# A change to a kernel

A Trainium2 kernel in Tile for eight cores. Each change is traced through the code before it is run; then its result is given, and at the end why.

## The inputs

From the reference program:

~~~python
kernel_name = 'mk_perceiver_d1_seqx_r2_18a80c'
~~~

The reference program's inputs, by name, type and shape, before any split over the cores:

~~~text
x: bfloat16 [4, 128, 512]
ctx_768: bfloat16 [4, 2048, 384]
L0_xattn_Wq: bfloat16 [512, 512]
L0_xattn_bq: bfloat16 [512]
L0_xattn_Wk: bfloat16 [384, 512]
L0_xattn_bk: bfloat16 [512]
L0_xattn_Wv: bfloat16 [384, 512]
L0_xattn_bv: bfloat16 [512]
L0_attn_W_dq: bfloat16 [512, 128]
L0_attn_W_uq: bfloat16 [128, 512]
L0_attn_q_ln_g: bfloat16 [128]
L0_attn_q_ln_b: bfloat16 [128]
L0_attn_W_dkv: bfloat16 [512, 128]
L0_attn_W_ukv: bfloat16 [128, 1024]
L0_attn_kv_ln_g: bfloat16 [128]
L0_attn_kv_ln_b: bfloat16 [128]
L0_attn_W_o: bfloat16 [512, 512]
L0_ffn_gate_w: bfloat16 [16, 512]
L0_ffn_bias_e: bfloat16 [16]
L0_ffn_up_w: bfloat16 [16, 256, 512]
L0_ffn_down_w: bfloat16 [16, 512, 256]
L0_ffn_shared_up: bfloat16 [1024, 512]
L0_ffn_shared_down: bfloat16 [512, 1024]
~~~

## The kernel

This version passes the check below.

~~~python
import concourse.bass as bass
from concourse import mybir
from concourse.replica_groups import get_hbm_peer
BF = mybir.dt.bfloat16
F32 = mybir.dt.float32
ALU = mybir.AluOpType
ACTF = mybir.ActivationFunctionType
AX = mybir.AxisListType
GROUPS = [list(range(8))]
EPS = 1e-5
NEG = -1.0e30
ALL = ("core_a", "core_b", "hbm")
PAIR = ("core_a", "core_b")
def input_shard_spec():
    return {
        "x": (PAIR, None, None),
        "ctx_768": (PAIR, "hbm", None),
        "L0_ffn_up_w": (ALL, None, None),
        "L0_ffn_down_w": (ALL, None, None),
        "L0_ffn_shared_up": (ALL, None),
        "L0_ffn_shared_down": (None, ALL),
    }
def kernel(tc, ins, outs):
    nc = tc.nc
    with (
        tc.sbuf_pool(name="wt", bufs=1) as wt,
        tc.sbuf_pool(name="wk", bufs=1) as wk,
        tc.psum_pool(name="ps", bufs=1) as ps,
    ):
        mlp = wt.tile([128, 3], F32, name="mlp")
        oTp = wt.tile([128, 3, 128], BF, name="oTp")
        every = [wt.tile([128, 8, 128], BF, name=f"every{h}") for h in range(2)]
        cwr = nc.dram_tensor("cwr", (2, 8, 64), BF, kind="Internal").ap()
        a2 = [wt.tile([128, 512], BF, name=f"a2{c}") for c in range(4)]
        fin = wt.tile([64, 8, 512], BF, name="fin")
        fin2 = wt.tile([16, 8, 512], BF, name="fin2")
        shared = [mlp[:], oTp[:], every[0][:], every[1][:], cwr[:, :, :], a2[0][:], a2[1][:], a2[2][:], a2[3][:], fin[:], fin2[:]]
        with (
            tc.collective(replica_groups=GROUPS, shared_outs=shared, sems=16) as cc,
            tc.manual_schedule(),
        ):
            _body(tc, nc, ins, outs[0], wt, wk, ps, cc, mlp, oTp, every, cwr, a2, fin, fin2)
def _body(tc, nc, ins, out, wt, wk, ps, cc, mlp, oTp, every, cwr, a2, fin, fin2):
    V, S, T, P, SP = nc.vector, nc.scalar, nc.tensor, nc.gpsimd, nc.sync
    def tp(shape, dt=BF):
        return ps.tile(shape, dt, name="tp", tag="tp", bufs=2)
    def pw(shape, dt=BF):
        return ps.tile(shape, dt, name="pw", tag="pw", bufs=2)
    def mm(shape, dt=F32):
        return ps.tile(shape, dt, name="mm", tag="mm", bufs=4)
    def sb(shape, dt, name):
        return wk.tile(shape, dt, name=name, tag=name, bufs=1)
    warm = wt.tile([128, 512], BF, name="warm")
    V.memset(warm[:], 0.0)
    def dummy(ap, n, w=512):
        for _ in range(n):
            T.matmul(ap, warm[:, 0:128], warm[:, 0:w], start=True, stop=True)
    mh = wt.tile([128, 2], F32, name="mh")
    V.memset(mh[:], -0.5)
    jnk = wt.tile([128, 2], F32, name="jnk")
    S.activation(jnk[:], mh[:], ACTF.Exp)
    dm = pw([128, 512], F32)
    dummy(dm[:], 7)
    ident = wt.tile([128, 128], BF, name="ident")
    P.memset(ident[:], 0.0)
    P.affine_select(out=ident[:], in_=ident[:], compare_op=ALU.not_equal, fill=1.0, base=0,
                    pattern=[[-1, 128]], channel_multiplier=1)
    onesr = wt.tile([1, 128], BF, name="onesr")
    P.memset(onesr[:], 1.0)
    ones1 = wt.tile([128, 128], BF, name="ones1")
    P.memset(ones1[:], 1.0)
    onesm = wt.tile([128, 128], BF, name="onesm")
    P.memset(onesm[:], 1.0 / 512.0)
    bqr = wt.tile([4, 128], BF, name="bqr")
    S.dma_start(out=bqr[:], in_=ins["L0_xattn_bq"][:].rearrange("(a p) -> a p", a=4))
    isel = wt.tile([128, 8, 64], BF, name="isel")
    pid = V.partition_id()
    half = pid % 2
    V.tensor_copy(isel[:, 0, :], ident[:, bass.ds(half * 64, 64)])
    S.copy(isel[:, 1, :], isel[:, 0, :])
    S.copy(isel[:, 2:4, :], isel[:, 0:2, :])
    S.copy(isel[:, 4:8, :], isel[:, 0:4, :])
    def load(name, shape, src, eng=SP):
        t = wt.tile(shape, BF, name=name)
        eng.dma_start(out=t[:], in_=src)
        return t
    cp = "(c p) h -> p c h"
    xb = load("xb", [128, 512], ins["x"][0])
    wkn = load("wkn", [128, 3, 512], ins["L0_xattn_Wk"][:, :].rearrange(cp, p=128))
    wq = load("wq", [128, 4, 512], ins["L0_xattn_Wq"][:, :].rearrange(cp, p=128))
    cv = ins["ctx_768"][0].rearrange("(j c p) d -> p j c d", p=128, c=2)
    ctxn = [load(f"ctxn{j}", [128, 2, 384], cv[:, j]) for j in range(4)]
    wv = load("wv", [128, 3, 512], ins["L0_xattn_Wv"][:, :].rearrange(cp, p=128))
    rows = wt.tile([1, 528], BF, name="rows")
    SP.dma_start(out=rows[:, 0:512], in_=ins["L0_xattn_bv"][:].rearrange("(a p) -> a p", a=1))
    wd = wt.tile([128, 4, 256], BF, name="wd")
    SP.dma_start(out=wd[:, :, 0:128], in_=ins["L0_attn_W_dq"][:, :].rearrange(cp, p=128))
    SP.dma_start(out=wd[:, :, 128:256], in_=ins["L0_attn_W_dkv"][:, :].rearrange(cp, p=128))
    vec = wt.tile([4, 128], BF, name="vec")
    for i, n in enumerate(["L0_attn_q_ln_g", "L0_attn_q_ln_b", "L0_attn_kv_ln_g", "L0_attn_kv_ln_b"]):
        SP.dma_start(out=vec[i : i + 1, :], in_=ins[n][:].rearrange("(a p) -> a p", a=1))
    won = load("won", [128, 4, 512], ins["L0_attn_W_o"][:, :].rearrange(cp, p=128))
    wun = wt.tile([128, 5, 512], BF, name="wun")
    SP.dma_start(out=wun[:, 4, :], in_=ins["L0_ffn_shared_up"][:, :])
    gw = load("gw", [16, 512], ins["L0_ffn_gate_w"][:, :])
    SP.dma_start(out=rows[:, 512:528], in_=ins["L0_ffn_bias_e"][:].rearrange("(a p) -> a p", a=1))
    SP.dma_start(out=wun[:, 0:4, :], in_=ins["L0_ffn_up_w"][:, :, :].rearrange("e (c p) d -> p (e c) d", p=128))
    mask4 = wt.tile([128, 4, 128], BF, name="mask4")
    P.memset(mask4[:], 0.0)
    P.affine_select(out=mask4[:], in_=mask4[:], compare_op=ALU.is_ge, fill=NEG, base=0,
                    pattern=[[0, 4], [-1, 128]], channel_multiplier=1)
    def ppow(out, in_):
        P.tensor_tensor(out, in_, mh[0 : out.shape[0], 0 : out.shape[-1]], ALU.pow)
    st = sb([128, 6], F32, "st")
    mv = sb([128, 2], F32, "mv")
    V.bn_stats(st[:], xb[:])
    V.bn_aggr(mv[:], st[:])
    ve = sb([128, 1], F32, "ve")
    V.tensor_scalar(ve[:], mv[:, 1:2], EPS, None, ALU.add)
    rstd = sb([128, 1], F32, "rstd")
    ppow(rstd[:], ve[:])
    oneh = wt.tile([4, 4, 128], BF, name="oneh")
    P.memset(oneh[:], 0.0)
    P.affine_select(out=oneh[:], in_=oneh[:], compare_op=ALU.not_equal, fill=1.0, base=0,
                    pattern=[[-1, 4], [0, 128]], channel_multiplier=1)
    qpad = wt.tile([128, 16, 64], BF, name="qpad")
    P.memset(qpad[:], 0.0)
    vaug = wt.tile([128, 16, 33], BF, name="vaug")
    P.memset(vaug[:, :, 32:33], 1.0)
    gs8 = wt.tile([64, 8], F32, name="gs8")
    P.memset(gs8[:], -1.0e30)
    xc = sb([128, 512], BF, "xc")
    V.tensor_scalar(xc[:], xb[:], mv[:, 0:1], None, ALU.subtract)
    drs = sb([128, 128], BF, "drs")
    V.tensor_scalar(drs[:], ident[:], rstd[:], None, ALU.mult)
    wkT = [wt.tile([128, 384], BF, name=f"wkT{hc}") for hc in range(4)]
    def prep_wk(hc, eng):
        t = mm([128, 3, 128], BF)
        for c in range(3):
            T.transpose(t[:, c, :], wkn[:, c, hc * 128 : (hc + 1) * 128], ident[:])
        eng(wkT[hc][:], t[:].rearrange("p a b -> p (a b)"))
    prep_wk(0, S.copy)
    prep_wk(1, S.copy)
    xnT = [sb([128, 2, 128], BF, f"xnT{h}") for h in range(2)]
    xt_l = []
    for h in range(2):
        t = tp([128, 2, 128], F32)
        for c in range(2):
            T.matmul(t[:, c, :], xc[:, (2 * h + c) * 128 : (2 * h + c + 1) * 128], drs[:], start=True, stop=True)
        xt_l.append(t)
    S.copy(xnT[0][:], xt_l[0][:])
    V.tensor_copy(xnT[1][:], xt_l[1][:])
    prep_wk(2, V.tensor_copy)
    prep_wk(3, S.copy)
    vt = mm([128, 4], BF)
    T.transpose(vt[:], bqr[:], ident[0:4, 0:4])
    bqT = wt.tile([128, 4], F32, name="bqT")
    S.copy(bqT[:], vt[:])
    q_ps = [pw([128, 2, 128], F32) for _ in range(2)]
    qT = [sb([128, 2, 128], BF, f"qT{h}") for h in range(2)]
    for hc in range(4):
        for ic in range(4):
            T.matmul(q_ps[hc // 2][:, hc % 2, :], wq[:, ic, hc * 128 : (hc + 1) * 128], xnT[ic // 2][:, ic % 2, :],
                     start=(ic == 0), stop=(ic == 3))
    for h in range(2):
        V.tensor_tensor(qT[h][:], q_ps[h][:], bqT[:, 2 * h : 2 * h + 2].unsqueeze(2).to_broadcast([128, 2, 128]), ALU.add)
    ctxT = [wt.tile([128, 2, 3, 128], BF, name=f"ctxT{j}") for j in range(4)]
    def prep_ctx(j, eng):
        t = (tp if j < 2 else pw)([128, 2, 3, 128])
        for k in range(2):
            for dc in range(3):
                T.transpose(t[:, k, dc, :], ctxn[j][:, k, dc * 128 : (dc + 1) * 128], ident[:])
        eng(ctxT[j][:], t[:])
    prep_ctx(0, S.copy)
    prep_ctx(1, V.tensor_copy)
    qk_ps = [mm([128, 128]), mm([128, 2, 128])]
    qkT = sb([128, 128], BF, "qkT")
    qkT2 = sb([128, 2, 128], BF, "qkT2")
    for c in (1, 2, 0):
        o = qk_ps[1][:, c - 1, :] if c else qk_ps[0][:]
        for hc in range(4):
            T.matmul(o, wkT[hc][:, c * 128 : (c + 1) * 128], qT[hc // 2][:, hc % 2, :], start=(hc == 0), stop=(hc == 3))
    V.tensor_scalar(qkT2[:], qk_ps[1][:], 512.0 ** -0.5, None, ALU.mult)
    S.mul(qkT[:], qk_ps[0][:], 512.0 ** -0.5)
    s_l = [mm([128, 4, 128]), mm([128, 4, 128])]
    def scores(j):
        for k in range(2):
            o = s_l[j // 2][:, 2 * (j % 2) + k, :]
            for dc in range(3):
                T.matmul(o, qkT2[:, dc - 1, :] if dc else qkT[:], ctxT[j][:, k, dc, :], start=(dc == 0), stop=(dc == 2))
    prep_ctx(2, S.copy)
    prep_ctx(3, V.tensor_copy)
    scores(0)
    scores(1)
    mx = sb([128, 2], F32, "mx")
    V.tensor_reduce(mx[:, 0:1], s_l[0][:].rearrange("p a b -> p (a b)"), AX.X, ALU.max)
    nm0 = sb([128, 1], F32, "nm0")
    V.tensor_scalar(nm0[:], mx[:, 0:1], -1.0, None, ALU.mult)
    scores(2)
    scores(3)
    V.tensor_reduce(mx[:, 1:2], s_l[1][:].rearrange("p a b -> p (a b)"), AX.X, ALU.max)
    ml = sb([128, 3], F32, "ml")
    V.tensor_scalar(ml[:, 0:1], mx[:, 1:2], -1.0, nm0[:], ALU.mult, ALU.min)
    b_ps = pw([128, 512], F32)
    T.matmul(b_ps[:], onesr[:], rows[:, 0:512], start=True, stop=True)
    cs = pw([128, 256], F32)
    for c in range(4):
        T.matmul(cs[:], onesm[:], wd[:, c, :], start=(c == 0), stop=(c == 3))
    xbv = sb([128, 512], F32, "xbv")
    l0 = sb([128, 1], F32, "l0")
    c0 = sb([128, 1], F32, "c0")
    pj = [sb([128, 4, 128], BF, f"pj{k}") for k in range(2)]
    pT = [sb([128, 4, 128], BF, f"pT{k}") for k in range(2)]
    S.activation(pj[0][:], s_l[0][:], ACTF.Exp, bias=nm0[:], accum_out=l0[:])
    S.activation(pj[1][:], s_l[1][:], ACTF.Exp, bias=ml[:, 0:1], accum_out=ml[:, 2:3])
    S.activation(c0[:], mx[:, 0:1], ACTF.Exp, bias=ml[:, 0:1])
    def turn_p(k):
        t = tp([128, 4, 128])
        for i in range(4):
            T.transpose(t[:, i, :], pj[k][:, i, :], ident[:])
        V.tensor_copy(pT[k][:], t[:])
    def weighted(o, k, dc):
        for i in range(4):
            T.matmul(o, ctxn[2 * k + i // 2][:, i % 2, dc * 128 : (dc + 1) * 128], pT[k][:, i, :], start=(i == 0), stop=(i == 3))
    o_0 = mm([128, 3, 128])
    turn_p(0)
    V.tensor_tensor(xbv[:], b_ps[:], xb[:], ALU.add)
    for dc in range(3):
        weighted(o_0[:, dc, :], 0, dc)
    V.tensor_tensor(ml[:, 1:2], l0[:], c0[:], ALU.mult)
    dc0 = sb([128, 128], BF, "dc0")
    V.tensor_scalar(dc0[:], ident[:], c0[:], None, ALU.mult)
    for arm in tc.SwitchCoreId([mybir.EngineType.Pool], n=128):
        pe = get_hbm_peer(arm.pa)
        cc.remote_dma(mlp[:], ml[:], remote_sem=cc.sems[0], pid=pe.peer_pid, routing_id=pe.peer_routing_id,
                      dma_engine_mask=pe.peer_dma_mask)
    cc.wait_inc(cc.sems[0], 16, acquire=[mlp[:]])
    csb = wt.tile([128, 256], BF, name="csb")
    S.copy(csb[:], cs[:])
    turn_p(1)
    c0_ps = pw([128, 128], F32)
    T.matmul(c0_ps[:], ones1[:], dc0[:], start=True, stop=True)
    c0b = sb([128, 128], F32, "c0b")
    S.copy(c0b[:], c0_ps[:])
    o_0s = sb([128, 3, 128], F32, "o_0s")
    V.tensor_tensor(o_0s[:], o_0[:], c0b[:].unsqueeze(1).to_broadcast([128, 3, 128]), ALU.mult)
    o_ps = [mm([128, 512]) for _ in range(3)]
    oT = sb([128, 3, 128], BF, "oT")
    for dc in range(3):
        weighted(o_ps[dc][:, 0:128], 1, dc)
        V.tensor_tensor(oT[:, dc, :], o_ps[dc][:, 0:128], o_0s[:, dc, :], ALU.add)
    lo = sb([128, 2], F32, "lo")
    V.tensor_tensor(lo[:, 0:1], ml[:, 1:2], ml[:, 2:3], ALU.add)
    nmn = sb([128, 1], F32, "nmn")
    ee = sb([128, 2], F32, "ee")
    V.tensor_tensor(nmn[:], ml[:, 0:1], mlp[:, 0:1], ALU.min)
    S.activation(ee[:, 0:1], ml[:, 0:1], ACTF.Exp, bias=nmn[:], scale=-1.0)
    S.activation(ee[:, 1:2], mlp[:, 0:1], ACTF.Exp, bias=nmn[:], scale=-1.0)
    V.tensor_tensor(lo[:, 1:2], mlp[:, 1:2], mlp[:, 2:3], ALU.add)
    wdc = wt.tile([128, 4, 256], BF, name="wdc")
    V.tensor_tensor(wdc[:], wd[:], csb[:].unsqueeze(1).to_broadcast([128, 4, 256]), ALU.subtract)
    lt = sb([128, 2], F32, "lt")
    V.tensor_tensor(lt[:], ee[:], lo[:], ALU.mult)
    V.tensor_tensor(lt[:, 0:1], lt[:, 0:1], lt[:, 1:2], ALU.add)
    V.reciprocal(lt[:, 0:1], lt[:, 0:1])
    V.tensor_scalar(ee[:], ee[:], lt[:, 0:1], None, ALU.mult)
    for arm in tc.SwitchCoreId([mybir.EngineType.Pool], n=128):
        pe = get_hbm_peer(arm.pa)
        cc.remote_dma(oTp[:], oT[:], remote_sem=cc.sems[1], pid=pe.peer_pid, routing_id=pe.peer_routing_id,
                      dma_engine_mask=pe.peer_dma_mask)
    cc.wait_inc(cc.sems[1], 16, acquire=[oTp[:]])
    wuq = wt.tile([128, 512], BF, name="wuq")
    wukv = wt.tile([128, 1024], BF, name="wukv")
    P.memset(wuq[0:1, 0:1], 0.0)
    P.memset(wukv[0:1, 0:1], 0.0)
    SP.dma_start(out=wuq[:], in_=ins["L0_attn_W_uq"][:, :])
    SP.dma_start(out=wukv[:], in_=ins["L0_attn_W_ukv"][:, :])
    wdn = wt.tile([128, 8, 256], BF, name="wdn")
    P.memset(wdn[0:1, 0, 0:1], 0.0)
    SP.dma_start(out=wdn[:], in_=ins["L0_ffn_down_w"][:, :, :].rearrange("e (c p) i -> p (e c) i", p=128))
    wsdn = wt.tile([128, 4, 128], BF, name="wsdn")
    P.memset(wsdn[0:1, 0, 0:1], 0.0)
    SP.dma_start(out=wsdn[:], in_=ins["L0_ffn_shared_down"][:, :].rearrange("(c p) i -> p c i", p=128))
    won2 = [wt.tile([128, 4, 2, 128], BF, name=f"won2{tt}") for tt in range(2)]
    def reorder(tt):
        for c in range(4):
            P.tensor_copy(won2[tt][:, c].rearrange("p u (s d) -> p u s d", s=4),
                          won[:, c, tt * 256 : tt * 256 + 256].rearrange("p (s u d) -> p u s d", s=4, u=2))
    reorder(0)
    reorder(1)
    vt = pw([128, 4])
    T.transpose(vt[:], vec[:], ident[0:4, 0:4])
    vecT = wt.tile([128, 4], F32, name="vecT")
    V.tensor_copy(vecT[:], vt[:])
    gwT = wt.tile([128, 4, 16], BF, name="gwT")
    def prep_gate():
        t = pw([128, 4, 16])
        for c in range(4):
            T.transpose(t[:, c, :], gw[:, c * 128 : (c + 1) * 128], ident[0:16, 0:16])
        S.mul(gwT[:], t[:], 0.5)
    biasb = wt.tile([64, 16], F32, name="biasb")
    def prep_bias():
        b_ps = tp([64, 16], F32)
        T.matmul(b_ps[:], onesr[:, 0:64], rows[:, 512:528], start=True, stop=True)
        V.tensor_scalar(biasb[:], b_ps[:], 0.5, None, ALU.add)
    upT = [wt.tile([128, 4, 128], BF, name=f"upT{i}") for i in range(5)]
    def prep_up(it, eng, bank=pw):
        t = bank([128, 4, 128])
        for c in range(4):
            T.transpose(t[:, c, :], wun[:, it, c * 128 : (c + 1) * 128], ident[:])
        eng(upT[it][:], t[:])
    prep_gate()
    prep_bias()
    x1 = sb([128, 512], BF, "x1")
    x1b = [x1[:, 256 * h : 256 * h + 256] for h in range(2)]
    for h in range(2):
        hs = slice(256 * h, 256 * h + 256)
        yo = mm([128, 256])
        for c in range(3):
            T.matmul(yo[:], oT[:, c, :], wv[:, c, hs], start=(c == 0), stop=(c == 2))
        V.scalar_tensor_tensor(xbv[:, hs], yo[:], ee[:, 0:1], xbv[:, hs], ALU.mult, ALU.add)
    prep_up(4, S.copy, tp)
    yp = [mm([128, 256]) for _ in range(2)]
    for h in range(2):
        hs = slice(256 * h, 256 * h + 256)
        for c in range(3):
            T.matmul(yp[h][:], oTp[:, c, :], wv[:, c, hs], start=(c == 0), stop=(c == 2))
        V.scalar_tensor_tensor(x1b[h], yp[h][:], ee[:, 1:2], xbv[:, hs], ALU.mult, ALU.add)
    woT = [[wt.tile([128, 512], BF, name=f"woT{a}{b}") for b in range(2)] for a in range(2)]
    woC = [[wt.tile([128, 512], BF, name=f"woC{a}{b}") for b in range(2)] for a in range(2)]
    wos = [wt.tile([128, 2], F32, name=f"wos{tt}") for tt in range(2)]
    def prep_wo(tt, u):
        t = pw([128, 4, 128])
        for c in range(4):
            T.transpose(t[:, c, :], won2[tt][:, c, u, :], ident[:])
        S.activation(woT[tt][u][:], t[:].rearrange("p a b -> p (a b)"), ACTF.Copy, accum_out=wos[tt][:, u : u + 1])
    def prep_wos(tt, eng):
        eng.tensor_scalar(wos[tt][:], wos[tt][:], 1.0 / 512.0, None, ALU.mult)
    def prep_woc(tt, u, eng):
        eng.tensor_scalar(woC[tt][u][:], woT[tt][u][:], wos[tt][:, u : u + 1], None, ALU.subtract)
    wosb = [wt.tile([128, 2], BF, name=f"wosb{b}") for b in range(2)]
    mvb = wt.tile([128, 1], BF, name="mvb")
    dnT = [wt.tile([128, 512], BF, name=f"dnT{i}") for i in range(5)]
    def prep_dn(it, eng, bank=pw):
        t = bank([128, 4, 128])
        for c in range(4):
            if it < 4:
                src = wdn[:, (it // 2) * 4 + c, (it % 2) * 128 : (it % 2 + 1) * 128]
            else:
                src = wsdn[:, c, :]
            T.transpose(t[:, c, :], src, ident[:])
        eng(dnT[it][:], t[:].rearrange("p a b -> p (a b)"))
    s_l2 = [mm([128, 4, 128]) for _ in range(2)]
    up0_ps = pw([128, 4, 128])
    for c in range(4):
        T.transpose(up0_ps[:, c, :], wun[:, 0, c * 128 : (c + 1) * 128], ident[:])
    x1T = [sb([128, 2, 128], BF, f"x1T{h}") for h in range(2)]
    stx = sb([128, 2, 6], F32, "stx")
    V.bn_stats(stx[:, 0, :], x1b[0])
    for h in range(2):
        t = tp([128, 2, 128])
        for c in range(2):
            T.transpose(t[:, c, :], x1[:, (2 * h + c) * 128 : (2 * h + c + 1) * 128], ident[:])
        (V.tensor_copy if h else S.copy)(x1T[h][:], t[:])
        if h == 0:
            up2_ps = pw([128, 4, 128])
            for c in range(4):
                T.transpose(up2_ps[:, c, :], wun[:, 2, c * 128 : (c + 1) * 128], ident[:])
    S.copy(upT[0][:], up0_ps[:])
    S.copy(upT[2][:], up2_ps[:])
    V.bn_stats(stx[:, 1, :], x1b[1])
    V.bn_aggr(mv[:], stx[:].rearrange("p a b -> p (a b)"))
    e1 = sb([128, 1], F32, "e1")
    z = tp([128, 256], F32)
    for c in range(4):
        T.matmul(z[:], x1T[c // 2][:, c % 2, :], wdc[:, c, :], start=(c == 0), stop=(c == 3))
    prep_wo(0, 0)
    prep_wo(0, 1)
    for b in range(2):
        T.matmul(s_l2[b][:], isel[:, 0:2, :], mask4[:], start=True, stop=False)
    prep_wo(1, 0)
    st2 = sb([128, 2, 6], F32, "st2")
    mv2 = sb([128, 2, 2], F32, "mv2")
    zn = sb([128, 2, 128], BF, "zn")
    V.bn_stats(st2[:, 0, :], z[:, 0:128])
    V.bn_stats(st2[:, 1, :], z[:, 128:256])
    V.bn_aggr(mv2[:, 0, :], st2[:, 0, :])
    V.tensor_scalar(e1[:], mv[:, 1:2], EPS, EPS, ALU.add, ALU.mult)
    V.bn_aggr(mv2[:, 1, :], st2[:, 1, :])
    va = sb([128, 2], F32, "va")
    V.tensor_scalar(va[:], mv2[:, :, 1], e1[:], None, ALU.add)
    co = sb([128, 2], F32, "co")
    ppow(co[:], va[:])
    x1c = sb([128, 512], BF, "x1c")
    for h in range(2):
        P.tensor_scalar(x1c[:, 256 * h : 256 * h + 256], x1b[h], mv[:, 0:1], None, ALU.subtract)
    for i in range(2):
        V.tensor_scalar(zn[:, i, :], z[:, i * 128 : (i + 1) * 128], mv2[:, i, 0:1], None, ALU.subtract)
    dq = sb([128, 64], BF, "dq")
    dk = sb([128, 128], BF, "dk")
    V.tensor_scalar(dq[:], isel[:, 0, :], co[:, 0:1], None, ALU.mult)
    V.tensor_scalar(dk[:], ident[:], co[:, 1:2], None, ALU.mult)
    tqw, tk = tp([128, 512], F32), tp([128, 128], F32)
    tq = tqw[:, 0:64]
    w11 = mm([128, 4, 128], BF)
    for c in range(4):
        T.transpose(w11[:, c, :], won2[1][:, c, 1, :], ident[:])
    up3_ps = mm([128, 4, 128], BF)
    for c in range(4):
        T.transpose(up3_ps[:, c, :], wun[:, 3, c * 128 : (c + 1) * 128], ident[:])
    T.matmul(tq, zn[:, 0, :], dq[:], start=True, stop=True)
    T.matmul(tk[:], zn[:, 1, :], dk[:], start=True, stop=True)
    ckT = sb([128, 128], BF, "ckT")
    cqT = sb([128, 64], BF, "cqT")
    V.tensor_scalar(cqT[:], tq, vecT[:, 0:1], vecT[:, 1:2], ALU.mult, ALU.add)
    V.tensor_copy(upT[3][:], up3_ps[:])
    S.activation(ckT[:], tk[:], ACTF.Identity, scale=vecT[:, 2:3], bias=vecT[:, 3:4])
    qh = [pw([128, 8, 64], F32), pw([128, 4, 64], F32)]
    dummy(qh[0][:].rearrange("p a b -> p (a b)"), 1)
    for a in range(2):
        for c in range(4):
            T.matmul(qh[a][:, c, :], wuq[:, c * 128 : (c + 1) * 128], cqT[:], start=True, stop=True)
    kp = [tp([128, 2, 128], F32), tp([128, 2, 128], F32)]
    for c in range(4):
        T.matmul(kp[c // 2][:, c % 2, :], wukv[:, c * 128 : (c + 1) * 128], ckT[:], start=True, stop=True)
    def st_mask(b):
        s_l2.append((tp if b else mm)([128, 4, 128], F32))
        T.matmul(s_l2[2 + b][:], mask4[:, 0, :], isel[:], start=True, stop=False)
    st_mask(0)
    kT = [sb([128, 2, 128], BF, f"kT{a}") for a in range(2)]
    def put_q(cpair, r, act=False):
        c0 = 2 * cpair
        dst = qpad[32 * r : 32 * r + 32, :, :].rearrange("p (c r) q -> p r c q", r=4)[:, r, c0 : c0 + 2]
        src = qh[r % 2][32 * r : 32 * r + 32, c0 : c0 + 2, :]
        if act:
            S.mul(dst, src, 32.0 ** -0.5)
        else:
            V.tensor_scalar(dst, src, 32.0 ** -0.5, None, ALU.mult)
    put_q(0, 1, True)
    for r in (0, 2, 3):
        put_q(0, r)
    S.copy(kT[0][:], kp[0][:])
    S.copy(kT[1][:], kp[1][:])
    put_q(1, 1, True)
    put_q(1, 3, True)
    put_q(1, 0)
    put_q(1, 2)
    S.activation(woT[1][1][:], w11[:].rearrange("p a b -> p (a b)"), ACTF.Copy, accum_out=wos[1][:, 1:2])
    prep_wos(0, P)
    P.tensor_copy(wosb[0][:], wos[0][:])
    P.tensor_copy(mvb[:], mv[:, 0:1])
    prep_woc(0, 0, P)
    prep_woc(0, 1, P)
    nmb = [sb([128, 4], BF, f"nmb{b}") for b in range(2)]
    pT2 = [sb([128, 4, 128], BF, f"pT2{b}") for b in range(2)]
    nmT = [sb([4, 128], BF, f"nmT{b}") for b in range(2)]
    for b in range(2):
        s_ps = s_l2[b]
        for k in range(4):
            s = 4 * b + k
            T.matmul(s_ps[:, k, :], qpad[:, 2 * s : 2 * s + 2, :], kT[b][:, k // 2, :], start=False, stop=(k == 3))
        V.tensor_reduce(nmb[b][:], s_ps[:], AX.X, ALU.max, negate=True)
        if b == 0:
            st_mask(1)
    def st_scores(b):
        for c in range(2):
            T.matmul(s_l2[2 + b][:, 2 * c : 2 * c + 2, :], kT[b][:, c, :], qpad[:, 4 * (2 * b + c) : 4 * (2 * b + c) + 4, :],
                     start=False, stop=False)
    def fold(b):
        for k in range(4):
            T.matmul(s_l2[2 + b][:, k, :], oneh[:, k, :], nmT[b][:], start=False, stop=(k == 3))
        S.activation(pT2[b][:], s_l2[2 + b][:], ACTF.Exp)
    v_ps = pw([128, 512], F32)
    T.matmul(v_ps[:], ckT[:], wukv[:, 512:1024], start=True, stop=True)
    st_scores(0)
    nt = tp([4, 128])
    T.transpose(nt[:], nmb[0][:], ident[:])
    S.copy(nmT[0][:], nt[:])
    S.copy(vaug[:, :, 0:32], v_ps[:].rearrange("p (h d) -> p h d", d=32))
    st_scores(1)
    nt = tp([4, 128])
    T.transpose(nt[:], nmb[1][:], ident[:])
    V.tensor_copy(nmT[1][:], nt[:])
    fold(0)
    xtw = [mm([128, 8, 64]), mm([128, 8, 64])]
    xt = [t[:, 0:2, :] for t in xtw]
    fold(1)
    prep_wos(1, V)
    P.tensor_copy(wosb[1][:], wos[1][:])
    prep_woc(1, 0, V)
    prep_woc(1, 1, V)
    prep_dn(4, V.tensor_copy)
    prep_dn(2, S.copy)
    av = [sb([128, 4, 32], BF, f"av{b}") for b in range(2)]
    avT = [sb([128, 2, 64], BF, f"avT{b}") for b in range(2)]
    def attend(b):
        a_ps = tp([128, 4, 33], F32)
        for k in range(4):
            for u in range(2):
                h0 = slice(64 * u, 64 * u + 64)
                T.matmul(a_ps[h0, k, :], pT2[b][:, k, h0], vaug[:, 2 * (4 * b + k) + u, :], start=True, stop=True)
        rl = sb([128, 4], F32, f"rl{b}")
        V.reciprocal(rl[:], a_ps[:, :, 32])
        return a_ps, rl
    def divide(b, a_ps, rl):
        V.tensor_tensor(av[b][:], a_ps[:, :, 0:32], rl[:].unsqueeze(2).to_broadcast([128, 4, 32]), ALU.mult)
    def turn(b):
        t = (mm if b else tp)([128, 128], BF)
        T.transpose(t[:], av[b][:].rearrange("p a b -> p (a b)"), ident[:])
        (S.copy if b else V.tensor_copy)(avT[b][:], t[:].rearrange("p (u q) -> p u q", u=2))
    def add_xt(b, h):
        for c in (2 * h, 2 * h + 1):
            for u in range(2):
                T.matmul(xt[h][:, c % 2, :], woC[b][u][:, 128 * c : 128 * c + 128], avT[b][:, u, :],
                         start=False, stop=(b == 1 and c % 2 == 1 and u == 1))
    at = [attend(0), attend(1)]
    divide(0, *at[0])
    divide(1, *at[1])
    prep_dn(0, S.copy)
    for h in range(2):
        T.matmul(xt[h], warm[:, 0:128], warm[:, 0:128], start=True, stop=False)
    for h in range(2):
        for c in range(2):
            T.matmul(xt[h][:, c, :], x1c[:, 256 * h + 128 * c : 256 * h + 128 * c + 128], isel[:, 0, :], start=False, stop=False)
    turn(0)
    turn(1)
    prep_up(1, V.tensor_copy)
    add_xt(0, 0)
    add_xt(0, 1)
    mine = [sb([128, 2, 64], BF, f"mine{h}") for h in range(2)]
    msq = [sb([128, 2, 64], BF, f"msq{h}") for h in range(2)]
    for h in range(2):
        add_xt(1, h)
        (V.tensor_copy if h else S.copy)(mine[h][:], xt[h])
        for c0, c1, sem in ((0, 2, 8),) if h else ((0, 1, 2), (1, 2, 14)):
            dst = every[h][:, :, 64 * c0 : 64 * c1]
            inc = cc.remote_dma_broadcast_einops(dst, mine[h][:, c0:c1, :].rearrange("p c q -> p (c q)"),
                                                 remote_sem=cc.sems[sem], repeat="R p f -> S p R f")
            cc.wait_inc(cc.sems[sem], inc, acquire=[dst])
    S.activation(msq[0][:], mine[0][:], ACTF.Square)
    V.tensor_tensor(msq[1][:], mine[1][:], mine[1][:], ALU.mult)
    prep_dn(1, S.copy)
    lg_ps = mm([64, 16])
    lg = lg_ps[:]
    for c in range(4):
        T.matmul(lg, mine[c // 2][:, c % 2, :], gwT[:, c, :], start=(c == 0), stop=(c == 3))
    mo = tp([64, 2], F32)
    var = mo[:, 1:2]
    T.matmul(mo[:, 0:1], isel[:, 0, :], mvb[:], start=True, stop=False)
    for b in range(2):
        for u in range(2):
            T.matmul(mo[:, 0:1], avT[b][:, u, :], wosb[b][:, u : u + 1], start=False, stop=(b == 1 and u == 1))
    for c in range(4):
        T.matmul(var, msq[c // 2][:, c % 2, :], onesm[:, 0:1], start=(c == 0), stop=(c == 3))
    ve3 = sb([64, 1], F32, "ve3")
    V.tensor_scalar(ve3[:], var, EPS, None, ALU.add)
    mb = sb([64, 1], F32, "mb")
    mean = sb([64, 1], F32, "mean")
    V.tensor_scalar(mb[:], mo[:, 0:1], ve3[:], None, ALU.mult)
    V.tensor_copy(mean[:], mo[:, 0:1])
    rr = sb([64, 1], F32, "rr")
    ppow(rr[:], ve3[:])
    sel = wt.tile([128, 112], BF, name="sel")
    P.memset(sel[:], 0.0)
    P.tensor_copy(sel[:, 48:64], ident[:, 0:16])
    for r in range(1, 8):
        P.tensor_tensor(sel[:, 48:64], sel[:, 48:64], ident[:, 16 * r : 16 * r + 16], ALU.add)
    prep_dn(3, V.tensor_copy)
    xs = mm([64, 4, 128], BF)
    for c in range(4):
        T.transpose(xs[:, c, :], mine[c // 2][:, c % 2, :], ident[:])
    sc0 = sb([64, 16], F32, "sc0")
    S.activation(sc0[:], lg, ACTF.Tanh, scale=rr[:])
    x2v = sb([64, 256], BF, "x2v")
    x2r = sb([64, 257], F32, "x2r")
    x2rc = sb([16, 257], F32, "x2rc")
    S.activation(x2v[:], xs[:, 2:4, :].rearrange("p a b -> p (a b)"), ACTF.Identity, scale=ve3[:], bias=mb[:])
    S.activation(x2r[:, 0:256], xs[:, 0:2, :].rearrange("p a b -> p (a b)"), ACTF.Identity, bias=mean[:])
    scb = sb([64, 4, 4], F32, "scb")
    V.scalar_tensor_tensor(scb[:].rearrange("p g k -> p (g k)"), sc0[:], 0.5, biasb[:], ALU.mult, ALU.add)
    scr = sb([64, 4, 4], F32, "scr")
    scrf = scr[:].rearrange("p g k -> p (g k)")
    pr = sb([64, 4, 6], F32, "pr")
    V.tensor_tensor(pr[:, :, 0:3], scb[:, :, 0:3], scb[:, :, 1:4], ALU.add)
    V.tensor_tensor(pr[:, :, 3:5], scb[:, :, 0:2], scb[:, :, 2:4], ALU.add)
    V.tensor_tensor(pr[:, :, 5:6], scb[:, :, 0:1], scb[:, :, 3:4], ALU.add)
    V.tensor_scalar(scrf, sc0[:], 0.5, 0.5, ALU.mult, ALU.add)
    V.reduce_max(gs8[:, 0:4], pr[:], axis=AX.X)
    g8 = sb([64, 8], F32, "g8")
    V.max(g8[:], gs8[:])
    msk = sb([64, 4, 4], F32, "msk")
    mskf = msk[:].rearrange("p g k -> p (g k)")
    V.scalar_tensor_tensor(msk[:], gs8[:, 0:4].unsqueeze(2).to_broadcast([64, 4, 4]), g8[:, 1:2], scb[:],
                           ALU.is_ge, ALU.mult)
    m8 = sb([64, 8], F32, "m8")
    V.max(m8[:], mskf)
    w16 = sb([64, 16], F32, "w16")
    ws = sb([64, 1], F32, "ws")
    V.scalar_tensor_tensor(w16[:], mskf, m8[:, 3:4], scrf, ALU.is_ge, ALU.mult, accum_out=ws[:])
    V.tensor_scalar(ws[:], ws[:], 1e-20, 1.0 / 2.5, ALU.add, ALU.mult)
    V.reciprocal(ws[:], ws[:])
    cwp = sb([64, 16], BF, "cwp")
    V.tensor_scalar(cwp[:], w16[:], ws[:], None, ALU.mult)
    V.tensor_tensor(x2r[:, 256:257], rr[:], rr[:], ALU.mult)
    cwT = sb([16, 64], BF, "cwT")
    hT = [sb([128, 512], BF, f"hT{i}") for i in range(5)]
    perm = "p (s t i) -> p s t i"
    def hview(it):
        return hT[it][:].rearrange("p (t s i) -> p s t i", t=4, s=8)
    hr = {}
    ups = {}
    def up_mm(it, cs_):
        for c in cs_:
            T.matmul(ups[it][:], upT[it][:, c, :], every[c // 2][:, :, (c % 2) * 64 : (c % 2) * 64 + 64],
                     start=(c == 0), stop=(c == 3))
    def act(it):
        h = sb([128, 512], BF, f"hr{it}")
        S.activation(h[:], ups[it][:], ACTF.Relu)
        if it == 4:
            V.tensor_tensor(hview(4), h[:].rearrange(perm, s=8, t=4), h[:].rearrange(perm, s=8, t=4), ALU.mult)
        else:
            (P if it == 3 else V).tensor_tensor(h[:], h[:], h[:], ALU.mult)
        hr[it] = h
    for it, bank in ((4, tp), (0, pw), (1, tp)):
        ups[it] = bank([128, 512], F32)
        up_mm(it, (0,))
    for it in (4, 0, 1):
        up_mm(it, (1,))
    up_mm(4, (2, 3))
    up_mm(0, (2, 3))
    up_mm(1, (2,))
    t = pw([16, 64])
    T.transpose(t[:], cwp[:], ident[0:64, 0:64])
    V.tensor_copy(cwT[:], t[:])
    up_mm(1, (3,))
    act(4)
    inc = cc.remote_dma_broadcast_einops(cwr[:, :, :], cwT[:], remote_sem=cc.sems[3], rearrange="R (S e) t -> S e R t")
    cc.wait_inc(cc.sems[3], inc, acquire=[cwr[:, :, :]])
    act(0)
    act(1)
    ups[2] = tp([128, 512], F32)
    up_mm(2, range(4))
    act(2)
    ups[3] = tp([128, 512], F32)
    up_mm(3, range(4))
    y = [[mm([128, 512])] for _ in range(3)]
    y.append([mm([128, 256]), None])
    cwb = [sb([128, 512], BF, f"cwb{e}") for e in range(2)]
    for e in range(2):
        SP.dma_start(out=cwb[e][:], in_=cwr[e].rearrange("r t -> (r t)").partition_broadcast(128))
    SP.dma_start(out=x2rc[:], in_=x2r[48:64, :])
    y[3][1] = pw([128, 256], F32)
    for tt in range(3):
        T.matmul(y[tt][0][:], hT[4][:, tt * 128 : (tt + 1) * 128], dnT[4][:], start=True, stop=False)
    for k in range(2):
        T.matmul(y[3][k][:], hT[4][:, 384:512], dnT[4][:, 256 * k : 256 * k + 256], start=True, stop=False)
    groups = [((0, 1), slice(0, 32), 0), ((2,), slice(0, 48), 32), ((3,), slice(48, 64), 0)]
    f_ps = [[tp([64, 256], F32) for _ in range(2)], [], []]
    def residual(g):
        sl = groups[g][1]
        T.matmul(f_ps[g][1][0 : sl.stop - sl.start, :], ident[0:64, sl], x2v[:], start=True, stop=False)
    def total(g):
        tts, sl, _ = groups[g]
        for tt in tts:
            w = sel[:, 48 - 16 * tt + sl.start : 48 - 16 * tt + sl.stop]
            for k in range(2):
                T.matmul(f_ps[g][k][0 : sl.stop - sl.start, :], w, a2[tt][:, 256 * k : 256 * k + 256],
                         start=(k == 0 and tt == tts[0]), stop=(tt == tts[-1]))
    residual(0)
    def weigh(it, g):
        tk_ = (slice(None), slice(None), slice(2 * g, 2 * g + 2))
        V.tensor_tensor(hview(it)[tk_], hr[it][:].rearrange(perm, s=8, t=4)[tk_], cwb[it // 2][:].rearrange(perm, s=8, t=4)[tk_],
                        ALU.mult)
    act(3)
    for it, g in ((0, 0), (1, 0), (2, 0), (0, 1), (1, 1), (3, 0), (2, 1), (3, 1)):
        weigh(it, g)
    part = [sb([128, 512], BF, f"part{tt}") for tt in range(4)]
    def send(tt, cols, sem, eng, src):
        eng(part[tt][:, cols], src)
        inc = cc.remote_dma_broadcast_einops(a2[tt][:, cols], part[tt][:, cols], remote_sem=cc.sems[sem],
                                             rearrange="R (S i) f -> S (R i) f")
        cc.wait_inc(cc.sems[sem], inc, acquire=[a2[tt][:, cols]])
    for tt, it in ((0, 0), (0, 1), (1, 0), (0, 2), (1, 1), (0, 3), (1, 2), (1, 3), (2, 0), (2, 1), (2, 2), (2, 3)):
        T.matmul(y[tt][0][:], hT[it][:, tt * 128 : (tt + 1) * 128], dnT[it][:], start=False, stop=(it == 3))
        if it == 3:
            send(tt, slice(0, 512), 9 + tt, V.tensor_copy if tt == 1 else S.copy, y[tt][0][:])
    for k in range(2):
        for it in range(4):
            T.matmul(y[3][k][:], hT[it][:, 384:512], dnT[it][:, 256 * k : 256 * k + 256], start=False, stop=(it == 3))
        send(3, slice(256 * k, 256 * k + 256), (12, 15)[k], S.copy if k else V.tensor_copy, y[3][k][:])
    ov = out.rearrange("b (h q) f -> q (b h) f", h=2)
    late = []
    def finish(g):
        tts, sl, r0 = groups[g]
        rows_g = slice(r0, r0 + 16 * len(tts))
        xg = x2rc if g == 2 else x2r
        r2g = xg[rows_g, 256:257]
        fo = sb([64, 512], BF, f"fo{g}")
        V.scalar_tensor_tensor(fo[rows_g, 0:256], f_ps[g][0][rows_g, :], r2g, xg[rows_g, 0:256],
                               ALU.mult, ALU.add)
        S.mul(fo[rows_g, 256:512], f_ps[g][1][rows_g, :], r2g)
        pieces = [(slice(r0 + 16 * i, r0 + 16 * i + 16), 16 * tt, slice(0, 512)) for i, tt in enumerate(tts)]
        if g == 2:
            pieces = [(rows_g, 48, slice(256 * k, 256 * k + 256)) for k in range(2)]
        for i, (rs, q0, cols) in enumerate(pieces):
            dst = (fin2[:, :, cols] if g == 2 else fin[rs])
            sem = cc.sems[((4, 6), (7,), (13, 5))[g][i]]
            inc = cc.remote_dma_broadcast_einops(dst, fo[rs, cols], remote_sem=sem, repeat="R p f -> S p R f")
            cc.wait_inc(sem, inc, acquire=[dst])
            if not (g == 2 and i):
                late.append((ov[q0 : q0 + 16], fin2[:] if g == 2 else dst))
    total(0)
    finish(0)
    f_ps[1] = [mm([64, 256], F32), mm([64, 256], F32)]
    f_ps[2] = [mm([64, 256], F32), pw([64, 256], F32)]
    residual(1)
    total(1)
    finish(1)
    residual(2)
    total(2)
    finish(2)
    for i in (0, 1, 3, 2):
        (S if i == 3 else SP).dma_start(out=late[i][0], in_=late[i][1])
~~~

## The check

Each version is built for the chip and then run in the instruction-level simulator with its race detector on. The run must end, and the outputs must be finite and agree with the reference within bounds. A version can fail by a data race, a semaphore race, a deadlock, NaN or inf, wrong values, a read of memory that it has not written, or a refusal by the build. The simulator fills memory that was never written with NaN and refuses most reads of bytes that still belong to an earlier tile. Tile gives a tile its slot at its first write; tiles of one tag take their slots in the order in which the code first writes them, while other ready work may be reordered; a deadlock over slots is found when the kernel is built. The race detector takes semaphore waits and drains, with what follows from them, as order. Queue order serves between TensorE's matmuls and transposes, except in the row-tile case below; on another engine it does not order a compute instruction's write after an earlier compute instruction's read, whatever the distance. It also counts as data races, when nothing orders them, two engines on one PSUM bank and 32-partition quadrant, reads included; two matmuls from different row tiles of one tiling mode into one bank and quadrant; and two Pool instructions in which different Q7 cores both read or both write the same 16 partitions, the cores being counted from each operand's start partition. A wait on an engine's compute instruction covers its earlier compute instructions. Most reads of SBUF or PSUM bytes last written under another tensor's name are refused, padding included.

## Change 1, to the kernel above

~~~diff
--- before.py
+++ after.py
@@ -214,19 +214,17 @@
     S.activation(pj[0][:], s_l[0][:], ACTF.Exp, bias=nm0[:], accum_out=l0[:])
     S.activation(pj[1][:], s_l[1][:], ACTF.Exp, bias=ml[:, 0:1], accum_out=ml[:, 2:3])
     S.activation(c0[:], mx[:, 0:1], ACTF.Exp, bias=ml[:, 0:1])
-    def turn_p(k):
+    def turn_p(k, eng):
         t = tp([128, 4, 128])
         for i in range(4):
             T.transpose(t[:, i, :], pj[k][:, i, :], ident[:])
-        V.tensor_copy(pT[k][:], t[:])
+        eng(pT[k][:], t[:])
     def weighted(o, k, dc):
         for i in range(4):
             T.matmul(o, ctxn[2 * k + i // 2][:, i % 2, dc * 128 : (dc + 1) * 128], pT[k][:, i, :], start=(i == 0), stop=(i == 3))
     o_0 = mm([128, 3, 128])
-    turn_p(0)
+    turn_p(0, V.tensor_copy)
     V.tensor_tensor(xbv[:], b_ps[:], xb[:], ALU.add)
-    for dc in range(3):
-        weighted(o_0[:, dc, :], 0, dc)
     V.tensor_tensor(ml[:, 1:2], l0[:], c0[:], ALU.mult)
     dc0 = sb([128, 128], BF, "dc0")
     V.tensor_scalar(dc0[:], ident[:], c0[:], None, ALU.mult)
@@ -237,28 +235,32 @@
     cc.wait_inc(cc.sems[0], 16, acquire=[mlp[:]])
     csb = wt.tile([128, 256], BF, name="csb")
     S.copy(csb[:], cs[:])
-    turn_p(1)
+    turn_p(1, S.copy)
+    for dc in range(3):
+        weighted(o_0[:, dc, :], 0, dc)
     c0_ps = pw([128, 128], F32)
     T.matmul(c0_ps[:], ones1[:], dc0[:], start=True, stop=True)
     c0b = sb([128, 128], F32, "c0b")
     S.copy(c0b[:], c0_ps[:])
+    wdc = wt.tile([128, 4, 256], BF, name="wdc")
+    V.tensor_tensor(wdc[:], wd[:], csb[:].unsqueeze(1).to_broadcast([128, 4, 256]), ALU.subtract)
     o_0s = sb([128, 3, 128], F32, "o_0s")
     V.tensor_tensor(o_0s[:], o_0[:], c0b[:].unsqueeze(1).to_broadcast([128, 3, 128]), ALU.mult)
+    nmn = sb([128, 1], F32, "nmn")
+    ee = sb([128, 2], F32, "ee")
     o_ps = [mm([128, 512]) for _ in range(3)]
     oT = sb([128, 3, 128], BF, "oT")
     for dc in range(3):
         weighted(o_ps[dc][:, 0:128], 1, dc)
         V.tensor_tensor(oT[:, dc, :], o_ps[dc][:, 0:128], o_0s[:, dc, :], ALU.add)
+        if dc:
+            continue
+            V.tensor_tensor(nmn[:], ml[:, 0:1], mlp[:, 0:1], ALU.min)
+            S.activation(ee[:, 0:1], ml[:, 0:1], ACTF.Exp, bias=nmn[:], scale=-1.0)
+            S.activation(ee[:, 1:2], mlp[:, 0:1], ACTF.Exp, bias=nmn[:], scale=-1.0)
     lo = sb([128, 2], F32, "lo")
     V.tensor_tensor(lo[:, 0:1], ml[:, 1:2], ml[:, 2:3], ALU.add)
-    nmn = sb([128, 1], F32, "nmn")
-    ee = sb([128, 2], F32, "ee")
-    V.tensor_tensor(nmn[:], ml[:, 0:1], mlp[:, 0:1], ALU.min)
-    S.activation(ee[:, 0:1], ml[:, 0:1], ACTF.Exp, bias=nmn[:], scale=-1.0)
-    S.activation(ee[:, 1:2], mlp[:, 0:1], ACTF.Exp, bias=nmn[:], scale=-1.0)
     V.tensor_tensor(lo[:, 1:2], mlp[:, 1:2], mlp[:, 2:3], ALU.add)
-    wdc = wt.tile([128, 4, 256], BF, name="wdc")
-    V.tensor_tensor(wdc[:], wd[:], csb[:].unsqueeze(1).to_broadcast([128, 4, 256]), ALU.subtract)
     lt = sb([128, 2], F32, "lt")
     V.tensor_tensor(lt[:], ee[:], lo[:], ALU.mult)
     V.tensor_tensor(lt[:, 0:1], lt[:, 0:1], lt[:, 1:2], ALU.add)
~~~

### Trace

1. The diff, hunk by hunk.
   - `turn_p(k)` becomes `turn_p(k, eng)`; the PSUM evacuation of tag `tp` goes through `eng`.
   - `turn_p(0, V.tensor_copy)` keeps the engine; the three `weighted(o_0[:, dc, :], 0, dc)` calls (tag `mm`) leave this place.
   - `turn_p(1, S.copy)` moves the second copy to ScalarE; the `weighted` calls on `o_0` come after it.
   - `wdc` and its subtract move up, after `S.copy(c0b[:], c0_ps[:])`.
   - `nmn` and `ee` are declared before the `o_ps` loop.
   - In the loop, `if dc: continue` is added, followed at the same indentation as `continue` by the min into `nmn` and the two Exp activations into `ee`.
   - The old `nmn`/`ee` instructions and the old `wdc` lines are removed after the loop.

2. `turn_p(1, S.copy)`: `S.copy(pT[1][:], t[:])` reads PSUM BF16 [128, 4, 128] and writes SBUF BF16. ScalarE may read PSUM at any dtype, and the passing code already uses `S.copy` as `eng` on BF16 transposes in `prep_ctx(0, S.copy)`. Legal. `pT[1]` is read by TensorE in `weighted(o_ps[dc]..., 1, dc)`, a cross-engine dependency that is tracked from the tile accesses. Closed.

3. `weighted(o_0..., 0, dc)` after `turn_p(1, ...)`: does tag `mm` (bufs=4) still rotate? The `mm` order around here is `qk_ps` (2), `s_l` (2), `o_0`, then `o_ps` (3). In program order the first write of `s_l[0]`, `s_l[1]`, `o_0`, `o_ps[0..2]` is unchanged among `mm` tiles. `o_0` takes the slot of `qk_ps[1]` or `qk_ps[0]`, whose readers (`V.tensor_scalar(qkT2...)`, `S.mul(qkT...)`) are long before. `o_ps[0..2]` need the other `qk_ps` slot and the `s_l` slots, read by the Exp activations, also before. No cycle. Tag `tp`: `turn_p(0)` then `turn_p(1)`, two slots, order unchanged. Tag `pw`: `b_ps`, `cs`, then `c0_ps`; `c0_ps` takes the slot of `b_ps` or of `cs`, whose reads by `xbv` and `csb` are earlier. Closed.

4. Does the deferred `o_0` meet its reader? `V.tensor_tensor(o_0s[:], o_0[:], c0b[:]...)` comes after both the matmuls and `S.copy(c0b[:], c0_ps[:])`. `pT[0]` is still live, with its own name and tag. Every group over `i` has `start=(i == 0)`, `stop=(i == 3)`, three groups closed in turn in one bank; a `start` clears bits only after the earlier group has finished. Holds.

5. `wdc` moved up: reads `wd` (loaded by SP) and `csb` (written by `S.copy(csb[:], cs[:])` just above). Both writers precede. Its reader `T.matmul(z[:], ..., wdc[:, c, :], ...)` is far below. Closed.

6. The loop, by hand. The body is:
   `weighted(...)`; `V.tensor_tensor(oT[:, dc, :], ...)`; `if dc:` with suite `continue`, `V.tensor_tensor(nmn...)`, `S.activation(ee[:, 0:1]...)`, `S.activation(ee[:, 1:2]...)`.
   The three instructions stand at the same depth as `continue`, inside the `if`.
   - dc = 0: `if 0` is false; the whole suite is skipped. Nothing issued.
   - dc = 1: `if 1` is true; `continue` leaves the trip before the three lines.
   - dc = 2: the same.
   So the min into `nmn` and the two Exp into `ee` are never issued. The code is unreachable; it is legal Python, so no syntax error arises.

7. Is there another writer of `ee` or `nmn` before a read? The post-loop lines that wrote them were removed. The next access to `ee` is `V.tensor_tensor(lt[:], ee[:], lo[:], ALU.mult)`, a read of `ee[128, 2]` F32. Later `V.tensor_scalar(ee[:], ee[:], lt[:, 0:1], None, ALU.mult)` is the first write, after that read, and itself reads `ee`. The tag of `ee` is its own name with bufs=1, so no earlier tile under that tag wrote its slot. `nmn` is then never touched at all.

8. What does the read of `ee` meet? A tile gets its slot at its first write. At the multiply into `lt`, `ee` has had no write, so either the build refuses a tile read with no slot, or the read meets, in the run, bytes never written, which hold the check's NaN fill. The check's own list names a read of memory that it has not written. The Trainium skill does not say how the builder treats it. Either way the first cause is a read of never-written memory; NaN in `lt` and `x1` would be only its consequence.

9. Does any fault come earlier? Up to the `lt` line: `cc.remote_dma(mlp[:], ml[:], ...)` still follows the write of `ml[:, 1:2]`, and `cc.wait_inc(cc.sems[0], 16, acquire=[mlp[:]])` stands. `mlp` was read by the min and the second Exp; now its first reader is `V.tensor_tensor(lo[:, 1:2], mlp[:, 1:2], mlp[:, 2:3], ALU.add)`, still after the acquire. The remote DMA of `oT` follows the loop, with all three `oT` columns written. No race or semaphore change is seen.

10. Weighing. The engine swap, the reordered `o_0` matmuls and the moved `wdc` are all closed by their dependencies and slot order. The one certain fault, on every schedule, is that `ee` loses its only initial writers, since they sit behind an unconditional `continue`, and the multiply into `lt` reads it unwritten. The forecast is a failure as a read of memory never written, whether it is reported when the kernel is built or in the run; NaN is the alternative label should the fill be noticed only by value.

Verdict before the run: it reads memory that it has not written, or goes out of bounds (chance of passing: 2 in 100).

### Result

The version read memory that it had not written, or went out of bounds.

~~~text
concourse.bass_interp.WorkerFailure: Worker process crashed during simulation: 3 (exit code 1), 4 (exit code 1), 8 (exit code 1)
Worker 3 raised RuntimeError: Attempt to read data for sbuf tensor ee_548 (id: 80) accessed memory that's uninitialized
(The other workers' errors are in this exception's `raised`, and on stderr.)
~~~

## Trying a fix

Steps 6 to 8 found this fault: the message's `ee_548` is the tile `ee`, read unwritten by the multiply into `lt`, and Worker 3 is one of the crashed workers 3, 4 and 8. The three lines behind `continue` have to leave the `if dc:` suite so that they run at dc = 0.

~~~diff
--- before.py
+++ after.py
@@ -256,7 +256,7 @@
         if dc:
             continue
-            V.tensor_tensor(nmn[:], ml[:, 0:1], mlp[:, 0:1], ALU.min)
-            S.activation(ee[:, 0:1], ml[:, 0:1], ACTF.Exp, bias=nmn[:], scale=-1.0)
-            S.activation(ee[:, 1:2], mlp[:, 0:1], ACTF.Exp, bias=nmn[:], scale=-1.0)
+        V.tensor_tensor(nmn[:], ml[:, 0:1], mlp[:, 0:1], ALU.min)
+        S.activation(ee[:, 0:1], ml[:, 0:1], ACTF.Exp, bias=nmn[:], scale=-1.0)
+        S.activation(ee[:, 1:2], mlp[:, 0:1], ACTF.Exp, bias=nmn[:], scale=-1.0)
     lo = sb([128, 2], F32, "lo")
     V.tensor_tensor(lo[:, 0:1], ml[:, 1:2], ml[:, 2:3], ALU.add)
~~~

At dc = 0 the min and both Exp run once, so both columns of `ee` are written before `lt` reads them. The remaining `oT` additions now stand behind a VectorE read of `mlp`, but the peer sends `ml` before its own loop, so no cycle forms. The four `mm` slots still hold `o_0` and three `o_ps`. No tile is added; a second fault hidden in the reordered lines is the small remaining risk. Chance of passing: 93 in 100.

The patched version passed the check.

The pass confirms that the three lines, now outside the suite of `if dc:`, write `ee` before `lt` reads it; the patched version was not run on a chip. It cures the fault and takes back no part of the change. At dc = 1 and 2 the additions into `oT` now follow the min that reads `mlp`. Placing the three lines just before `lo` would also serve, but would give up that position.

## Why change 1 failed

The deciding rule, that a VectorE instruction's read of SBUF memory never written is refused, comes from the check and the message. Before the change, the min into `nmn` and the two Exp activations stood after the loop under no condition, so both columns of `ee` were written before the multiply into `lt`.

A chip would be harmed (not run): by the code, the softmax merge factors would come from whatever bytes SBUF held, and they scale the two attention terms that are added into both halves of `x1`.

The trace in hindsight. Steps 6 and 7 decided it, and both hold. Step 8 left open whether the build would refuse the unwritten tile or the run would; the result settles that: the build went through and the read was refused in simulation. The patched version keeps the engine swap, the later `o_0` matmuls and the earlier `wdc`, so steps 2 to 5, and what step 9 says of the sends and the acquire, are borne out in the simulator only; there the min is again the first reader of `mlp`. Step 3 judged the slot order without knowing exactly which `mm` slot each tile takes; its finding of no cycle stands.

To carry over. When a change moves the writes that a tile's first read needs into a Python loop or under a condition, run every trip by hand, note what `continue` makes unreachable, and confirm that a write is still issued before the tile's first read.
